# A change to a kernel

A Trainium2 kernel in raw Bass. Each change is traced through the code before it is run; then its result is given, and at the end why.

## The inputs

From the reference program:

~~~python
kernel_name = 'mk_decoder_preln_d1_seqx_r8_05e152'
~~~

The reference program's inputs, by name, type and shape:

~~~text
x: float32 [32, 128, 128]
ctx_1024: float32 [32, 128, 128]
L0_attn_w_qkv: float32 [384, 128]
L0_attn_w_out: float32 [128, 128]
L0_xattn_Wq: float32 [128, 128]
L0_xattn_bq: float32 [128]
L0_xattn_Wk: float32 [128, 128]
L0_xattn_bk: float32 [128]
L0_xattn_Wv: float32 [128, 128]
L0_xattn_bv: float32 [128]
L0_xattn_Wo: float32 [128, 128]
L0_xattn_bo: float32 [128]
L0_ffn_gate_w: float32 [128, 8]
L0_ffn_w1: float32 [8, 128, 512]
L0_ffn_w2: float32 [8, 512, 128]
~~~

## The kernel

This version passes the check below. Parts that the changes do not touch are left out, as marked.

~~~python
import math
from itertools import zip_longest
import numpy as np
import concourse.bass as bass
from concourse import mybir
P = 128
B = 32
HEADS, HD = 16, 8
BLK = 32
NBLK = P // BLK
# ... lines 11 to 18 stand in the diff
MASKED = -1e30
E, F, TOPK = 8, 512, 2
FC = F // P
TOKENS = B * P
CAP = TOKENS + P
ROW = P + 4
BLOCKS = (TOKENS * TOPK + E * (P - 1)) // P
# ... lines 26 to 41 stand in the diff
    c[:, C_IDENT:C_IDENT + P] = np.eye(P)
    inv = (1.0 / np.float32(10000.0) ** (np.arange(0, HD, 2, dtype=np.float32) / np.float32(HD))).astype(np.float32)
    ang = (np.arange(P, dtype=np.float32)[:, None] * inv[None, :]).astype(np.float32)
    cos, sin = np.cos(ang).astype(np.float32), np.sin(ang).astype(np.float32)
# ... lines 46 to 69 stand in the diff
        c[p, C_REGION:C_REGION + E] = np.arange(E) * CAP
    return c
def build(nc, x_in, ctxT_in, consts_in, wself_in, wcross_in, cols_in, rows_in, gate_in, w1_in, w2_in, out):
    from contextlib import ExitStack
    F32, BF16, I32, U32 = mybir.dt.float32, mybir.dt.bfloat16, mybir.dt.int32, mybir.dt.uint32
    ALU, ACT, AX = mybir.AluOpType, mybir.ActivationFunctionType, mybir.AxisListType
    ctx = ExitStack()
    with ctx:
        def sb(name, shape, dt=F32):
            return ctx.enter_context(nc.sbuf_tensor(name, shape, dt))
        def pb(name):
            return ctx.enter_context(nc.psum_tensor(name, [P, 512], F32))
        def sem(name):
            return ctx.enter_context(nc.semaphore(name))
# ... lines 84 to 89 left out
        cols = sb("cols", [P, 2])
        rows = sb("rows", [P, 2 * P])
        gate = sb("gate", [P, E])
        w1 = sb("w1", [P, E * F])
# ... lines 94 to 100 stand in the diff
        mean_var = sb("mean_var", [P, 2, 2])
        eps = sb("eps", [P, 1])
# ... lines 103 to 106 left out
        xnT = sb("xnT", [P, 2, P])
        ctxT = sb("ctxT", [P, 2, P])
# ... lines 109 to 129 stand in the diff
        logits = sb("logits", [P, 2, E])
        top = sb("top", [P, 2, 8])
        top_at = sb("top_at", [P, 2, 8], U32)
        top_atf = sb("top_atf", [P, 2, TOPK])
# ... lines 134 to 148 left out
        skip = sb("skip", [P, E])
        past = sb("past", [P, 2, E])
# ... lines 151 to 158 stand in the diff
        gotT = sb("gotT", [P, 2, P])
# ... lines 160 to 166 stand in the diff
        s_consts, s_wself, s_w = sem("constants_loaded"), sem("self_weights_loaded"), sem("weights_loaded")
        s_moe_w = sem("expert_weights_loaded")
        s_const = sem("constants_made")
        s_zero = sem("buffers_cleared")
        s_ctx = [sem(f"ctx_loaded{i}") for i in range(2)]
        s_stats, s_mv, s_ve, s_rstd = sem("stats_made"), sem("mean_var_made"), sem("var_eps_made"), sem("rstd_made")
        s_xn, s_xTraw, s_xT = sem("xn_made"), sem("xT_in_psum"), sem("xT_made")
        s_bo = sem("bo_added")
# ... lines 175 to 182 stand in the diff
        s_aTraw, s_aT, s_proj, s_res = sem("attT_in_psum"), sem("attT_made"), sem("proj_in_psum"), sem("x_updated")
        s_st3, s_xn3, s_x3Traw, s_x3T = sem("stats3_made"), sem("xn3_made"), sem("x3T_in_psum"), sem("x3T_made")
        s_rows, s_gate, s_ratio = sem("rows_filled"), sem("gate_in_psum"), sem("ratio_made")
        s_choose, s_onehot, s_placed = sem("choosing_steps"), sem("onehot_made"), sem("places_in_psum")
        s_place, s_slot, s_begun = sem("placing_steps"), sem("slots_made"), sem("begin_moved")
# ... lines 188 to 196 left out
        s_sum, s_sum_pool, s_out = sem("results_added"), sem("results_added_by_pool"), sem("out_written")
        block = ctx.enter_context(nc.Block())
        def cv(at, n):
            return consts[:, at:at + n]
# ... lines 201 to 214 stand in the diff
        LAST = (B, B + 5)
        def emit(*steps_at_once):
# ... lines 217 to 233 left out
        def runs(h, c, lead):
            return not isinstance(h, int) or 0 <= c + lead < B
        def wait(eng, s, value):
            if not isinstance(value, int) or value > 0:
                eng.wait_ge(s, value)
        def plain(eng):
            eng.sem_inc(s_plain, 1)
# ... lines 241 to 256 left out
        def _(sp):
# ... lines 258 to 281 left out
            for t in range(B // CH):
                if t in POOL_CHUNKS:
                    sp.wait_ge(s_sum_pool, TOPK * (POOL_CHUNKS.index(t) + 1))
                else:
                    sp.wait_ge(s_sum, TOPK * (DVE_CHUNKS.index(t) + 1))
                sp.dma_start(ov[:, t * CH:(t + 1) * CH, :], xs[:, t * CH:(t + 1) * CH, :]).then_inc(s_out, 16)
            sp.wait_ge(s_out, 16 * (B // CH))
# ... lines 289 to 518 stand in the diff
                if not own and runs(h, c, 4):
                    nc.gpsimd.wait_ge(s_xn, count(4) + 1)
                    nc.gpsimd.tensor_tensor(x_of(TURN * h + (c + 4)), x_of(TURN * h + (c + 4)), rows[:, P:2 * P], ALU.add).then_inc(s_bo, 1)
                yield
# ... lines 523 to 536 left out
            def add_result(h, c):
                if runs(h, c, -1):
                    n = TURN * h + (c - 1 + base)
                    nc.vector.wait_ge(s_proj, n + 1)
                    if not own:
                        nc.vector.wait_ge(s_bo, n - base + 1)
                    nc.vector.tensor_tensor(x_of(TURN * h + (c - 1)), x_of(TURN * h + (c - 1)), p_proj, ALU.add).then_inc(s_res, 1)
            def normalise(h, c):
                norm_now, norm3_now = runs(h, c, 4), not own and runs(h, c, -2)
                if norm_now or norm3_now:
                    n = TURN * h + (c + 4 + base)
                    nc.vector.wait_ge(s_rstd, n + 1)
                    nc.vector.wait_ge(s_mv, n + 1)
                    if norm_now:
                        wait(nc.vector, s_xTraw, n - 1)
                        nc.vector.tensor_scalar(xn[:, c % 2, :], x_of(TURN * h + (c + 4)), mean_var[:, 0, 0:1], rstd[:, 0:1],
                                                    ALU.subtract, ALU.mult).then_inc(s_xn, 1)
                    if norm3_now:
                        wait(nc.vector, s_rows, TURN * h + (c - 5))
                        nc.vector.tensor_scalar(xn3[:, (c - 2) % 4, :], x_of(TURN * h + (c - 2)), mean_var[:, 1, 0:1], rstd[:, 1:2],
                                                    ALU.subtract, ALU.mult).then_inc(s_xn3, 1)
            def turn_qk(h, c):
                if not runs(h, c, 2):
                    return
# ... lines 561 to 570 stand in the diff
                def at(lead):
# ... lines 572 to 620 stand in the diff
                    wait(nc.vector, s_rstd, n)
                    if runs(h, c, 5):
                        if own and isinstance(h, int) and c == -1:
# ... lines 624 to 630 left out
                    if runs(h, c, 5):
                        nc.vector.wait_ge(s_stats, n + 1)
                        plain(nc.vector)
                        a = nc.vector.bn_aggr(mean_var[:, 0, :], stats[:, 0, :])
                    if not own and runs(h, c, -1):
                        nc.vector.wait_ge(s_st3, at(-1) + 1)
# ... lines 637 to 645 stand in the diff
        def choosing(h, c):
            if c % 2 == 0 and runs(h, c, -4):
                return True, TURN // 2 * h + (c - 4) // 2
            return False, None
        def placing(h, c):
            if c % 2 == 1 and runs(h, c, -5):
                return True, TURN // 2 * h + (c - 5) // 2
            return False, None
        def route_pe(h, c):
# ... lines 655 to 660 stand in the diff
                    wait(nc.tensor, s_choose, CHOOSE_STEPS * (TURN // 2 * h + (c - 5) // 2) + 1)
                t = (c - 3) % 2
                nc.tensor.matmul(p_logits[:, t * E:(t + 1) * E], x3T[:, :], gate[:, :], start=True, stop=True).then_inc(s_gate, 1)
            now, pair = placing(h, c)
            if now:
                nc.tensor.wait_ge(s_onehot, pair + 1)
                mm = nc.tensor.matmul(p_place, before_bf[:, :], onehot[:, :, :].rearrange("p g e -> p (g e)"), start=True, stop=False,
                                      skip_group_check=True)
                for g in range(2 * TOPK):
                    mm = nc.tensor.matmul(p_place[:, (g + 1) * E:], ones_bf[:, :],
# ... lines 671 to 680 left out
        def route_act(h, c):
            if runs(h, c, -2):
                n = TURN * h + (c - 2)
                nc.scalar.wait_ge(s_x3Traw, n + 1)
                wait(nc.scalar, s_gate, n)
                nc.scalar.copy(x3T[:, :], p_x3T).then_inc(s_x3T, 1)
# ... lines 687 to 856 left out
        def read_rows(h, c, lead, first=None):
# ... lines 858 to 909 left out
        def expert_pool(h, c, _):
            n = U * h + c
            if block_there(h, c, -1):
                slot = (c - 1) % U
                nc.gpsimd.wait_ge(s_y, n)
                plain(nc.gpsimd)
                nc.gpsimd.indirect_dma_start(out=results, out_offset=bass.IndirectOffsetOnAxis(ap=result_at[:, slot:slot + 1], axis=0),
                                             in_=weighted[:, slot, :], in_offset=None,
                                             bounds_check=TOPK * TOKENS - 1, oob_is_err=False).then_inc(s_back[slot], 16)
        kinds = [attention(0), attention(1)]
        @block.tensor
        def _(pe):
# ... lines 922 to 928 stand in the diff
            expert_steps(pe, expert_pe)
# ... lines 930 to 938 stand in the diff
            send_pads(act, range(E // 2, E))
            act.wait_ge(s_tab, 1)
            expert_steps(act, expert_act)
        @block.gpsimd
        def _(pool):
# ... lines 944 to 950 stand in the diff
        @block.vector
        def _(dve):
            nc.vector.memset(eps[:, :], EPS).then_inc(s_const, 1)
# ... lines 954 to 971 stand in the diff
            for t in range(2):
                for k in range(TOPK):
                    nc.vector.tensor_scalar(result_no[:, t, k:k + 1], rowno, float(k * TOKENS + t * P), None, ALU.add).then_inc(s_const, 1)
# ... lines 975 to 986 left out
    qkv, wo = f(i["L0_attn_w_qkv"]), f(i["L0_attn_w_out"])
    half = np.arange(P).reshape(HEADS, 2, HD // 2)[:, ::-1].reshape(-1)
    q, k, v = qkv[0:P], qkv[P:2 * P], qkv[2 * P:]
    order = np.concatenate([np.arange(b * BLK, (b + 1) * BLK) for b in BLOCK_ORDER])
# ... lines 991 to 1013 left out
~~~

## The check

Each version is built for the chip and then run in the instruction-level simulator with its race detector on. The run must end, and the outputs must be finite and agree with the reference within bounds. A version can fail by a data race, a semaphore race, a deadlock, NaN or inf, wrong values, a read of memory that it has not written, or a refusal by the build. The simulator fills memory that was never written with NaN and refuses most reads of bytes that still belong to an earlier tile. The race detector takes semaphore waits and drains, with what follows from them, as order. Queue order serves between TensorE's matmuls and transposes, except in the row-tile case below; on another engine it does not order a compute instruction's write after an earlier compute instruction's read, whatever the distance. It also counts as data races, when nothing orders them, two engines on one PSUM bank and 32-partition quadrant, reads included; two matmuls from different row tiles of one tiling mode into one bank and quadrant; and two Pool instructions in which different Q7 cores both read or both write the same 16 partitions, the cores being counted from each operand's start partition. A wait on an engine's compute instruction covers its earlier compute instructions. Most reads of SBUF or PSUM bytes last written under another tensor's name are refused, padding included.

## Change 1, to the kernel above

~~~diff
--- before.py
+++ after.py
@@ -11,8 +11,10 @@
 G = 4
 NG = HEADS // G
 WIN = 2 * BLK
-PAIRS = HEADS // 2
-VC = 2 * HD + 2
+CHUNKS = 2 * NG
+VD = HD + 1
+VROW = G * VD
+HALF = NG // 2
 SELF_WINDOW, CROSS_WINDOW = 32, 16
 SCALE = 1.0 / math.sqrt(HD)
 EPS = 1e-5
@@ -26,16 +28,14 @@
 U = 8
 C_IDENT = 0
 C_COS = C_IDENT + P
-C_SIN = C_COS + 2 * P
-C_MASKS = C_SIN + 2 * P
-C_HEAD = C_MASKS + 2 * WIN
-C_GROUP = C_HEAD + G
-C_BEFORE = C_GROUP + NG
+C_SIN = C_COS + P
+C_MASKS = C_SIN + P
+C_HEAD = C_MASKS + 4 * WIN
+C_BEFORE = C_HEAD + G
 C_IOTA = C_BEFORE + P
 C_ROWNO = C_IOTA + E
 C_REGION = C_ROWNO + 1
 C_END = C_REGION + E
-KEYS_OF = [(0, None), (0, 1), (2, 1), (2, 3)]
 BLOCK_ORDER = (0, 2, 1, 3)
 def shape_constants():
     c = np.zeros((P, C_END), np.float32)
@@ -46,24 +46,20 @@
     feat = np.arange(P) % HD
     cosT = cos.T[feat % (HD // 2)]
     sinT = sin.T[feat % (HD // 2)] * np.where(feat < HD // 2, -1.0, 1.0)[:, None]
-    order = np.concatenate([np.arange(b * BLK, (b + 1) * BLK) for b in BLOCK_ORDER])
-    c[:, C_COS:C_COS + P], c[:, C_COS + P:C_COS + 2 * P] = cosT, cosT[:, order]
-    c[:, C_SIN:C_SIN + P], c[:, C_SIN + P:C_SIN + 2 * P] = sinT, sinT[:, order]
-    for q in range(P):
-        for slot in range(2):
-            block = KEYS_OF[q // BLK][slot]
-            for k in range(BLK):
-                if block is None:
-                    own, cross = False, k < min(q + 1, CROSS_WINDOW - 1 - q)
+    c[:, C_COS:C_COS + P], c[:, C_SIN:C_SIN + P] = cosT, sinT
+    for first in range(2):
+        for q in range(BLK):
+            for k in range(WIN):
+                key, at = k - BLK, q
+                if first and key < 0:
+                    own, cross = False, k < min(at + 1, CROSS_WINDOW - 1 - at)
                 else:
-                    key = block * BLK + k
-                    own = key <= q and q - key < SELF_WINDOW
-                    cross = key <= q and q - key < CROSS_WINDOW and key - (q - CROSS_WINDOW + 1) <= q
+                    own = key <= at and at - key < SELF_WINDOW
+                    cross = key <= at and at - key < CROSS_WINDOW and (not first or key - (at - CROSS_WINDOW + 1) <= at)
                 for n, allowed in enumerate((own, cross)):
-                    c[q, C_MASKS + n * WIN + slot * BLK + k] = 0.0 if allowed else MASKED
+                    c[q::BLK, C_MASKS + (2 * n + first) * WIN + k] = 0.0 if allowed else MASKED
     for p in range(P):
         c[p, C_HEAD + (p // HD) % G] = 1.0
-        c[p, C_GROUP + p // (G * HD)] = 1.0
         c[p, C_BEFORE + p + 1:C_BEFORE + P] = 1.0
         c[p, C_IOTA:C_IOTA + E] = np.arange(E)
         c[p, C_ROWNO] = p
@@ -94,7 +90,7 @@
         w2 = sb("w2", [P, E * F])
         ident_bf = sb("ident_bf", [P, P], BF16)
         minus_ident_bf = sb("minus_ident_bf", [P, P], BF16)
-        masks_bf = sb("masks_bf", [P, 2 * WIN], BF16)
+        masks_bf = sb("masks_bf", [P, 2, 2, WIN], BF16)
         ones_bf = sb("ones_bf", [P, P], BF16)
         before_bf = sb("before_bf", [P, P], BF16)
         stats = sb("stats", [P, 2, 6])
@@ -109,21 +105,22 @@
         turned_cos = sb("turned_cos", [P, 2, P])
         turned_sin = sb("turned_sin", [P, 2, P])
         qk = sb("qk", [P, 2, P])
-        q_groups = sb("q_groups", [P, NG, P])
-        k_heads = sb("k_heads", [P, G, P + BLK])
+        k_heads = sb("k_heads", [P, G, BLK + P])
         shift = sb("shift", [P, HEADS], BF16)
-        peak = sb("peak", [P, HEADS])
-        lowered = sb("lowered", [P, HEADS, WIN])
-        probs = sb("probs", [P, HEADS * WIN])
-        probsT = sb("probsT", [P, PAIRS, P])
-        values = sb("values", [P, 4, NBLK, PAIRS, VC])
-        inv_sum = sb("inv_sum", [P, PAIRS, 2])
+        probs = sb("probs", [P, 2, 2, HEADS // 2, BLK])
+        probsT = sb("probsT", [P, CHUNKS, P])
+        values = sb("values", [P, 4, NBLK + 1, NG, G, VD])
+        inv_sum = sb("inv_sum", [P, HEADS, 1])
+        bvcol = sb("bvcol", [P, 1])
+        bv_out = sb("bv_out", [P, P])
         att = sb("att", [P, P])
         attT = sb("attT", [P, P])
-        p_scores = [pb("p_scores0"), pb("p_scores1")]
-        p_probsT = [pb("p_probsT0"), pb("p_probsT1")]
-        p_qk, p_v, p_att, p_misc = pb("p_qk"), pb("p_v"), pb("p_att"), pb("p_misc")
-        p_xT, p_attT, p_proj = p_misc[:, 0:P], p_misc[:, P:2 * P], p_misc[:, 2 * P:3 * P]
+        p_scores = ctx.enter_context(nc.psum_tensor("p_scores", [P, HEADS, P], F32))
+        p_probsT, p_qk, p_v_bank, p_att_bank = pb("p_probsT"), pb("p_qk"), pb("p_v_bank"), pb("p_att_bank")
+        p_v, p_xT, p_x3T, p_bvo = [p_v_bank[:, i * P:(i + 1) * P] for i in range(4)]
+        p_att, p_attT, p_proj = p_att_bank[:, 0:NG * VROW], p_att_bank[:, 160:160 + P], p_att_bank[:, 288:288 + P]
+        p_logits, p_place = p_att_bank[:, 416:416 + 2 * E], p_att_bank[:, 432:432 + (2 * TOPK + 1) * E]
+        p_total = p_place[:, 2 * TOPK * E:]
         row = sb("row", [P, 4, TOPK, ROW])
         xn3 = sb("xn3", [P, 4, P])
         x3T = sb("x3T", [P, P])
@@ -151,8 +148,7 @@
         block_sum = sb("block_sum", [P, 2])
         block_f = sb("block_f", [P, 2])
         block_tab = sb("block_tab", [P, 2, BLOCKS], I32)
-        p_x3T, p_block = p_qk[:, 3 * P:4 * P], p_probsT[0][:, 0:2 * P]
-        p_logits, p_place, p_total = p_att[:, 160:160 + 2 * E], p_att[:, 192:192 + (2 * TOPK + 1) * E], p_att[:, 192 + 2 * TOPK * E:192 + (2 * TOPK + 1) * E]
+        p_block = p_probsT[:, 0:2 * P]
         got = sb("got", [P, U, ROW])
         w1_now = sb("w1_now", [P, 2, F])
         w2_now = sb("w2_now", [P, 2, F])
@@ -160,7 +156,9 @@
         hidden = sb("hidden", [P, 2, F])
         weighted = sb("weighted", [P, U, P])
         result_at = sb("result_at", [P, U], U32)
-        p_gotT, p_hidden, p_y = [p_misc[:, 0:P], p_qk[:, 0:P]], p_scores, [p_att[:, 0:P], p_v[:, 0:P]]
+        p_hidden = [p_scores[:, i * G:(i + 1) * G, :].rearrange("p g k -> p (g k)") for i in range(2)]
+        p_gotT = [p_scores[:, i * G, :] for i in range(2, 4)]
+        p_y = [p_att_bank[:, 0:P], p_v]
         CH = 4
         back = sb("back", [P, B // CH, TOPK, CH, P])
         s_x = [sem(f"x_loaded{i}") for i in range(2)]
@@ -175,8 +173,7 @@
         s_qkraw, s_rot, s_qk = sem("qk_in_psum"), sem("rotary_parts"), sem("qk_made")
         s_spread = sem("qk_spread")
         s_scores, s_max, s_shifted = sem("scores_made"), sem("max_made"), sem("scores_shifted")
-        s_masked = sem("scores_masked_by_dve")
-        s_grouped = sem("q_grouped")
+        s_rows_w, s_bvo, s_bvo_sb, s_bias = sem("bias_rows_loaded"), sem("bv_out_in_psum"), sem("bv_out_made"), sem("out_bias_made")
         s_probs, s_pTraw, s_pT = sem("probs_made"), sem("probsT_in_psum"), sem("probsT_made")
         s_vraw, s_v = sem("v_in_psum"), sem("v_made")
         s_attraw, s_inv, s_att = sem("att_in_psum"), sem("sums_inverted"), sem("att_made")
@@ -201,14 +198,10 @@
         def x_of(n):
             return x[:, bass.ts(n, P)]
         ident = cv(C_IDENT, P)
-        def key_step(j):
-            first, second = KEYS_OF[j]
-            at = BLOCK_ORDER.index(first)
-            return at, (NBLK if second is None else BLOCK_ORDER.index(second)) - at
-        def pair_of_blocks(tile, j):
-            at, step = key_step(j)
-            v = tile.rearrange("p h (b k) -> p h b k", k=BLK)
-            return v[:, :, at:at + step + 1:step, :]
+        def natural(tile):
+            return tile.rearrange("p (lo hi k) -> p hi lo k", lo=2, k=BLK)
+        def group_cols(tile, g):
+            return tile.rearrange("p (r g d) -> p r g d", g=G, d=HD)[:, :, g, :]
         FIRST = -5
         TURN = 4
         LOOP_FROM = (2, 8)
@@ -289,230 +282,239 @@
         def attention(kind):
             base = B * kind
             own = kind == 0
-            act_groups = 3 if own else 2
             w = wself if own else wcross
             wq, wqr, wk, wkr, wv, wo = (
                 [w[:, i * P:(i + 1) * P] for i in range(6)] if own
                 else [w[:, 0:P], None, w[:, P:2 * P], None, w[:, 2 * P:3 * P], w[:, 3 * P:4 * P]])
-            def dve_masks(half):
-                return own and half == 1
             def exists(h, c, lead):
                 return not isinstance(h, int) or 0 <= base + c + lead < 2 * B
-            def take_values(eng, h, c):
-                if runs(h, c, 2):
-                    n = TURN * h + (c + 2 + base)
-                    slot = (c + 2) % 4
-                    eng.wait_ge(s_vraw, n + 1)
-                    wait(eng, s_attraw, n - 3)
-                    if n_is_first(n):
-                        eng.wait_ge(s_zero, 3)
-                    for t in range(2):
-                        for key_slot in range(2):
-                            lo = t * WIN + key_slot * BLK
-                            for v in range(2):
-                                js = [j for j in range(NBLK) if KEYS_OF[j][key_slot] == 2 * v + key_slot]
-                                src = p_v[lo:lo + BLK, v * P:(v + 1) * P].rearrange("p (m t d) -> p m t d", t=2, d=HD)[:, :, t, :]
-                                src = src.unsqueeze(1).to_broadcast([BLK, len(js), PAIRS, HD])
-                                dst = values[lo:lo + BLK, slot, js[0]:js[-1] + 1, :, t * HD:(t + 1) * HD]
-                                if own:
-                                    a = nc.scalar.copy(dst, src)
-                                else:
-                                    bv = rows[lo:lo + BLK, 0:P].rearrange("p (m t d) -> p m t d", t=2, d=HD)[:, :, t, :]
-                                    a = nc.vector.tensor_tensor(dst, src, bv.unsqueeze(1).to_broadcast([BLK, len(js), PAIRS, HD]), ALU.add)
-                    a.then_inc(s_v, 1)
-            def project(h, c):
-                if runs(h, c, -1):
-                    n = TURN * h + (c - 1 + base)
-                    nc.tensor.wait_ge(s_aT, n + 1)
-                    nc.tensor.matmul(p_proj, attT[:, :], wo, start=True, stop=True).then_inc(s_proj, 1)
+            def folds_bias(h, c):
+                return not own and isinstance(h, int) and c == FIRST
             def pe_step(h, c):
                 def at(lead):
                     return TURN * h + (c + lead)
                 def count(lead):
                     return TURN * h + (c + lead + base)
+                def v_bank_read():
+                    if exists(h, c, 1):
+                        wait(nc.tensor, s_v, count(1) + 1)
+                    if exists(h, c, 2):
+                        wait(nc.tensor, s_xT, count(2) + 1)
+                    if not own and runs(h, c, -3):
+                        nc.tensor.wait_ge(s_x3T, at(-3) + 1)
                 if runs(h, c, 1):
                     n = count(1)
-                    for r in range(NG):
-                        half = r // 2
-                        if r % 2 == 0:
-                            if n_of_self(n):
-                                wait(nc.tensor, s_masked if half else s_shifted, n if half else 2 * n - 1)
-                            else:
-                                wait(nc.tensor, s_probs, 2 * n - 1 + half)
-                            if not dve_masks(half):
-                                nc.tensor.matmul(p_scores[half][:, :], ident_bf[:, :],
-                                                 masks_bf[:, kind * WIN:(kind + 1) * WIN].unsqueeze(1).to_broadcast([P, HEADS // 2, WIN]),
+                    for half in range(2):
+                        wait(nc.tensor, s_probs, 2 * n - 1 + half)
+                        plain(nc.tensor)
+                        for r in range(2 * half, 2 * half + 2):
+                            for j in range(NBLK):
+                                nc.tensor.matmul(p_scores[j * BLK:(j + 1) * BLK, r * G:(r + 1) * G, 0:WIN],
+                                                 ident_bf[r * BLK:(r + 1) * BLK, r * BLK:(r + 1) * BLK],
+                                                 masks_bf[r * BLK:(r + 1) * BLK, kind, int(j == 0), :].unsqueeze(1).to_broadcast([BLK, G, WIN]),
                                                  start=True, stop=False, skip_group_check=True)
-                        if r == 0:
-                            nc.tensor.wait_ge(s_spread, n + 1)
-                            nc.tensor.wait_ge(s_grouped, n + 1)
-                        for j in range(NBLK):
-                            out_ = p_scores[r // 2][j * BLK:(j + 1) * BLK, (r % 2) * G * WIN:(r % 2 + 1) * G * WIN]
-                            mm = nc.tensor.matmul(out_, q_groups[:, r, j * BLK:(j + 1) * BLK],
-                                                  pair_of_blocks(k_heads[:, :, :], j),
-                                                  start=dve_masks(r // 2), stop=dve_masks(r // 2) or r % 2 == 1, skip_group_check=True)
-                        if r % 2 == 1:
-                            mm.then_inc(s_scores, 1)
+                    nc.tensor.wait_ge(s_spread, n + 1)
+                    plain(nc.tensor)
+                    for half in range(2):
+                        for r in range(2 * half, 2 * half + 2):
+                            for j in range(NBLK):
+                                mm = nc.tensor.matmul(p_scores[j * BLK:(j + 1) * BLK, r * G:(r + 1) * G, 0:WIN],
+                                                      qk[r * BLK:(r + 1) * BLK, 0, j * BLK:(j + 1) * BLK],
+                                                      k_heads[r * BLK:(r + 1) * BLK, :, j * BLK:j * BLK + WIN],
+                                                      start=False, stop=False, skip_group_check=True)
+                        mm.then_inc(s_scores, 1)
+                yield
+                if runs(h, c, 2):
+                    n = count(2)
+                    nc.tensor.wait_ge(s_xT, n + 1)
+                    wait(nc.tensor, s_qk, n)
+                    tokens = xnT[:, (c + 2) % 2, :]
+                    if own:
+                        nc.tensor.matmul(p_qk[:, 0:P], wq, tokens, start=True, stop=True)
+                        nc.tensor.matmul(p_qk[:, P:2 * P], wk, tokens, start=True, stop=True)
+                        nc.tensor.matmul(p_qk[:, 2 * P:3 * P], wqr, tokens, start=True, stop=True)
+                        nc.tensor.matmul(p_qk[:, 3 * P:4 * P], wkr, tokens, start=True, stop=True).then_inc(s_qkraw, 1)
+                    else:
+                        slot = (c + 2) % 2
+                        nc.tensor.matmul(p_qk[:, 0:P], wq, tokens, start=True, stop=True)
+                        nc.tensor.wait_ge(s_ctx[slot], 8 * TURN * h + 16 * ((c + 2) // 2 + 1))
+                        nc.tensor.matmul(p_qk[:, P:2 * P], wk, natural(ctxT[:, slot, :]), start=True, stop=True).then_inc(s_qkraw, 1)
                 yield
                 if runs(h, c, -1):
                     n = count(-1)
                     nc.tensor.wait_ge(s_att, n + 1)
                     wait(nc.tensor, s_aT, n)
                     wait(nc.tensor, s_res, n)
-                    if exists(h, c, 2):
-                        nc.tensor.wait_ge(s_xT, count(2) + 1)
                     nc.tensor.transpose(p_attT, att[:, :], ident).then_inc(s_aTraw, 1)
-                yield
-                if runs(h, c, 2):
-                    n = count(2)
-                    nc.tensor.wait_ge(s_xT, n + 1)
-                    wait(nc.tensor, s_qk, n)
-                    if not own and runs(h, c, -3):
-                        nc.tensor.wait_ge(s_x3T, at(-3) + 1)
-                    q_tokens = xnT[:, (c + 2) % 2, :].rearrange("p (lo hi k) -> p hi lo k", lo=2, k=BLK)
-                    if own:
-                        nc.tensor.matmul(p_qk[:, 0:P], wq, q_tokens, start=True, stop=True)
-                        nc.tensor.matmul(p_qk[:, P:2 * P], wk, xnT[:, (c + 2) % 2, :], start=True, stop=True)
-                        nc.tensor.matmul(p_qk[:, 2 * P:3 * P], wqr, q_tokens, start=True, stop=True)
-                        nc.tensor.matmul(p_qk[:, 3 * P:4 * P], wkr, xnT[:, (c + 2) % 2, :], start=True, stop=True).then_inc(s_qkraw, 1)
-                    else:
-                        slot = (c + 2) % 2
-                        nc.tensor.matmul(p_qk[:, 0:P], wq, q_tokens, start=True, stop=True)
-                        nc.tensor.wait_ge(s_ctx[slot], 8 * TURN * h + 16 * ((c + 2) // 2 + 1))
-                        nc.tensor.matmul(p_qk[:, P:2 * P], wk, ctxT[:, slot, :], start=True, stop=True).then_inc(s_qkraw, 1)
-                yield
-                if own:
-                    project(h, c)
-                else:
-                    route_pe(h, c)
                 yield
                 if runs(h, c, 0):
                     n = count(0)
-                    for m in range(PAIRS):
-                        if m % 4 == 0:
-                            nc.tensor.wait_ge(s_probs, 2 * n + 1 + m // 4)
-                            wait(nc.tensor, s_pT, 2 * n - 1 + m // 4)
-                        mm = nc.tensor.transpose(p_probsT[m // 4][:, (m % 4) * P:(m % 4 + 1) * P],
-                                                 probs[:, m * P:(m + 1) * P], ident)
-                        if m % 4 == 3:
-                            mm.then_inc(s_pTraw, 1)
-                if not own:
-                    project(h, c)
-                yield
-                if runs(h, c, 2):
-                    n = count(2)
-                    wait(nc.tensor, s_v, n)
-                    src = xnT[:, (c + 2) % 2, :] if own else ctxT[:, (c + 2) % 2, :]
-                    for v in range(2):
-                        for quarter in range(4):
-                            pos = BLOCK_ORDER.index(2 * v + quarter % 2)
-                            mm = nc.tensor.matmul(p_v[quarter * BLK:(quarter + 1) * BLK, v * P:(v + 1) * P],
-                                                  src[:, pos * BLK:(pos + 1) * BLK], wv, start=True, stop=True)
-                    mm.then_inc(s_vraw, 1)
-                yield
-                if not own and runs(h, c, 1):
+                    nc.tensor.wait_ge(s_probs, 2 * n + 1)
+                    wait(nc.tensor, s_pT, 2 * n)
+                    turn_probs(0).then_inc(s_pTraw, 1)
+                yield
+                if runs(h, c, 1):
                     n = count(1)
                     for half in range(2):
                         nc.tensor.wait_ge(s_max, 2 * n + 1 + half)
-                        mm = nc.tensor.matmul(p_scores[half][:, :], minus_ident_bf[:, :],
-                                              shift[:, half * 8:half * 8 + 8].unsqueeze(2).to_broadcast([P, 8, WIN]),
-                                              start=False, stop=True, skip_group_check=True)
+                        for r in range(2 * half, 2 * half + 2):
+                            mm = nc.tensor.matmul(p_scores[:, r * G:(r + 1) * G, 0:WIN], minus_ident_bf[:, :],
+                                                  shift[:, r * G:(r + 1) * G].unsqueeze(2).to_broadcast([P, G, WIN]),
+                                                  start=False, stop=True, skip_group_check=True)
                         mm.then_inc(s_shifted, 1)
                 yield
+                if runs(h, c, -1):
+                    nc.tensor.wait_ge(s_aT, count(-1) + 1)
+                if not own:
+                    route_pe(h, c)
+                if runs(h, c, -1):
+                    nc.tensor.matmul(p_proj, attT[:, :], wo, start=True, stop=True).then_inc(s_proj, 1)
+                yield
+                if runs(h, c, 0):
+                    n = count(0)
+                    nc.tensor.wait_ge(s_probs, 2 * n + 2)
+                    nc.tensor.wait_ge(s_pT, 2 * n + 1)
+                    turn_probs(1).then_inc(s_pTraw, 1)
+                yield
+                if runs(h, c, 2):
+                    v_bank_read()
+                    src = xnT[:, (c + 2) % 2, :] if own else ctxT[:, (c + 2) % 2, :]
+                    for b in range(NBLK):
+                        pos = b if own else BLOCK_ORDER.index(b)
+                        for g in range(G):
+                            mm = nc.tensor.matmul(p_v[g * BLK:(g + 1) * BLK, b * BLK:(b + 1) * BLK],
+                                                  src[:, pos * BLK:(pos + 1) * BLK], group_cols(wv, g), start=True, stop=True)
+                    mm.then_inc(s_vraw, 1)
+                if not own and runs(h, c, -2):
+                    n = at(-2)
+                    v_bank_read()
+                    nc.tensor.wait_ge(s_xn3, n + 1)
+                    nc.tensor.transpose(p_x3T, xn3[:, (c - 2) % 4, :], ident).then_inc(s_x3Traw, 1)
                 if runs(h, c, 3):
                     n = count(3)
+                    v_bank_read()
                     nc.tensor.wait_ge(s_xn, n + 1)
-                    wait(nc.tensor, s_xT, n)
-                    wait(nc.tensor, s_res, count(0) if exists(h, c, -1) else 0)
                     nc.tensor.transpose(p_xT, xn[:, (c + 3) % 2, :], ident).then_inc(s_xTraw, 1)
-                yield
-                if not own and runs(h, c, -2):
-                    n = at(-2)
-                    nc.tensor.wait_ge(s_xn3, n + 1)
-                    wait(nc.tensor, s_x3T, n)
-                    if runs(h, c, 2):
-                        nc.tensor.wait_ge(s_qk, count(2) + 1)
-                    nc.tensor.transpose(p_x3T, xn3[:, (c - 2) % 4, :], ident).then_inc(s_x3Traw, 1)
+                if folds_bias(h, c):
+                    v_bank_read()
+                    nc.tensor.matmul(p_bvo, bvcol[:, 0:1].to_broadcast([P, P]), wo, start=True, stop=True).then_inc(s_bvo, 1)
                 yield
                 if runs(h, c, 0):
                     n = count(0)
                     slot = c % 4
                     nc.tensor.wait_ge(s_v, n + 1)
                     wait(nc.tensor, s_att, n)
+                    wait(nc.tensor, s_res, n)
                     if not own:
                         route_bank(nc.tensor, h, c)
-                    for m in range(PAIRS):
-                        if m % 4 == 0:
-                            nc.tensor.wait_ge(s_pT, 2 * n + 1 + m // 4)
-                        for j in range(NBLK):
-                            mm = nc.tensor.matmul(p_att[j * BLK:(j + 1) * BLK, m * VC:(m + 1) * VC],
-                                                  probsT[:, m, j * BLK:(j + 1) * BLK], values[:, slot, j, m, :],
-                                                  start=True, stop=True)
+                    for r in range(NG):
+                        if r % HALF == 0:
+                            nc.tensor.wait_ge(s_pT, 2 * n + 1 + r // HALF)
+                        for ks in range(2):
+                            for j in range(NBLK):
+                                mm = nc.tensor.matmul(p_att[j * BLK:(j + 1) * BLK, r * VROW:(r + 1) * VROW],
+                                                      probsT[:, 4 * (r // HALF) + 2 * ks + r % HALF, j * BLK:(j + 1) * BLK],
+                                                      values[:, slot, j + ks, r, :, :],
+                                                      start=(ks == 0), stop=(ks == 1), skip_group_check=True)
                     mm.then_inc(s_attraw, 1)
+            def turn_probs(half):
+                for i in range(CHUNKS // 2):
+                    ks, r = i // 2, i % 2
+                    mm = nc.tensor.transpose(p_probsT[:, i * P:(i + 1) * P],
+                                             probs[:, half, ks, r * G:(r + 1) * G, :].rearrange("p g k -> p (g k)"), ident)
+                return mm
             def act_step(h, c):
+                def at(lead):
+                    return TURN * h + (c + lead)
                 def count(lead):
                     return TURN * h + (c + lead + base)
+                def v_bank_written():
+                    if exists(h, c, 2):
+                        wait(nc.scalar, s_vraw, count(2) + 1)
+                    if exists(h, c, 3):
+                        wait(nc.scalar, s_xTraw, count(3) + 1)
+                    if not own and runs(h, c, -2):
+                        nc.scalar.wait_ge(s_x3Traw, at(-2) + 1)
+                def copy_probsT(half):
+                    n = count(0)
+                    nc.scalar.wait_ge(s_pTraw, 2 * n + 1 + half)
+                    nc.scalar.copy(probsT[:, 4 * half:4 * half + 4, :],
+                                   p_probsT[:, :].rearrange("p (m q) -> p m q", q=P)).then_inc(s_pT, 1)
+                def exponent(half):
+                    n = count(1)
+                    nc.scalar.wait_ge(s_shifted, 2 * n + 1 + half)
+                    wait(nc.scalar, s_pTraw, 2 * n - 1 + half)
+                    nc.scalar.activation(probs[:, half, :, :, :].rearrange("p s h k -> p h s k"),
+                                         p_scores[:, half * 8:half * 8 + 8, 0:WIN].rearrange("p h (s k) -> p h s k", s=2),
+                                         ACT.Exp, scale=SCALE).then_inc(s_probs, 1)
+                if not own and runs(h, c, 2):
+                    n = count(2)
+                    nc.scalar.wait_ge(s_qkraw, n + 1)
+                    wait(nc.scalar, s_spread, n)
+                    wait(nc.scalar, s_scores, 2 * n)
+                    nc.scalar.activation(qk[:, 1, :], p_qk[:, P:2 * P], ACT.Identity, bias=cols[:, 1:2])
+                    nc.scalar.activation(qk[:, 0, :], p_qk[:, 0:P], ACT.Identity, bias=cols[:, 0:1]).then_inc(s_qk, 1)
+                yield
                 if runs(h, c, -1):
                     n = count(-1)
                     nc.scalar.wait_ge(s_aTraw, n + 1)
                     wait(nc.scalar, s_proj, n)
                     nc.scalar.copy(attT[:, :], p_attT).then_inc(s_aT, 1)
                 yield
-                if not own and runs(h, c, 2):
-                    n = count(2)
-                    nc.scalar.wait_ge(s_qkraw, n + 1)
-                    wait(nc.scalar, s_spread, n)
-                    nc.scalar.activation(qk[:, 1, :], p_qk[:, P:2 * P], ACT.Identity, bias=cols[:, 1:2])
-                    nc.scalar.activation(qk[:, 0, :], p_qk[:, 0:P], ACT.Identity, bias=cols[:, 0:1]).then_inc(s_qk, 1)
-                yield
                 if runs(h, c, 0):
-                    n = count(0)
-                    wait(nc.scalar, s_attraw, n)
-                    for half in range(2):
-                        nc.scalar.wait_ge(s_pTraw, 2 * n + 1 + half)
-                        nc.scalar.copy(probsT[:, 4 * half:4 * half + 4, :],
-                                       p_probsT[half][:, :].rearrange("p (m q) -> p m q", q=P)).then_inc(s_pT, 1)
+                    wait(nc.scalar, s_attraw, count(0))
+                    copy_probsT(0)
+                yield
+                if runs(h, c, 1):
+                    exponent(0)
+                yield
+                if runs(h, c, 0):
+                    copy_probsT(1)
+                yield
+                if runs(h, c, 1):
+                    exponent(1)
+                yield
+                if runs(h, c, 3):
+                    n = count(3)
+                    v_bank_written()
+                    wait(nc.scalar, s_vraw, n - 1)
+                    nc.scalar.copy(xnT[:, (c + 3) % 2, :], p_xT).then_inc(s_xT, 1)
+                if not own and runs(h, c, -2):
+                    v_bank_written()
+                    wait(nc.scalar, s_gate, at(-2))
+                    nc.scalar.copy(x3T[:, :], p_x3T).then_inc(s_x3T, 1)
                 if runs(h, c, 2):
                     n = count(2)
-                    nc.scalar.wait_ge(s_qk, n + 1)
-                    wait(nc.scalar, s_scores, 2 * n)
-                    for r in range(act_groups):
-                        a = nc.scalar.activation(q_groups[:, r, :], qk[:, 0, :], ACT.Identity, scale=cv(C_GROUP + r, 1))
-                    a.then_inc(s_grouped, 1)
-                yield
-                if runs(h, c, 1):
-                    n = count(1)
-                    for half in range(2):
-                        nc.scalar.wait_ge(s_shifted, 2 * n + 1 + half)
-                        wait(nc.scalar, s_pTraw, 2 * n - 1 + half)
-                        nc.scalar.activation(probs[:, half * 512:half * 512 + 512],
-                                             lowered[:, half * 8:half * 8 + 8, :].rearrange("p h k -> p (h k)") if own else p_scores[half][:, :],
-                                             ACT.Exp, scale=SCALE).then_inc(s_probs, 1)
-                yield
-                if runs(h, c, 3):
-                    n = count(3)
-                    nc.scalar.wait_ge(s_xTraw, n + 1)
-                    wait(nc.scalar, s_vraw, n - 1)
-                    nc.scalar.copy(xnT[:, (c + 3) % 2, :].rearrange("p (lo hi k) -> p lo hi k", lo=2, k=BLK),
-                                   p_xT.rearrange("p (hi lo k) -> p lo hi k", lo=2, k=BLK)).then_inc(s_xT, 1)
-                if own:
-                    take_values(nc.scalar, h, c)
-                else:
+                    slot = (c + 2) % 4
+                    v_bank_written()
+                    wait(nc.scalar, s_attraw, n - 3)
+                    if n_is_first(n):
+                        nc.scalar.wait_ge(s_zero, 6)
+                    for g in range(G):
+                        lo = g * BLK
+                        a = nc.scalar.copy(values[lo:lo + BLK, slot, 1:, :, g, 0:HD],
+                                           p_v[lo:lo + BLK, :].rearrange("p (b r d) -> p b r d", b=NBLK, d=HD))
+                    a.then_inc(s_v, 1)
+                if folds_bias(h, c):
+                    v_bank_written()
+                    nc.scalar.wait_ge(s_bvo, 1)
+                    nc.scalar.copy(bv_out[:, :], p_bvo).then_inc(s_bvo_sb, 1)
+                if not own:
                     fill_rows(h, c)
-                    route_act(h, c)
                     ratio_act(h, c)
             def pool_step(h, c):
                 def count(lead):
                     return TURN * h + (c + lead + base)
+                if folds_bias(h, c):
+                    nc.gpsimd.wait_ge(s_bvo_sb, 1)
+                    nc.gpsimd.tensor_tensor(rows[:, P:2 * P], rows[:, P:2 * P], bv_out[:, :], ALU.add).then_inc(s_bias, 1)
+                    nc.gpsimd.wait_ge(s_bias, 1)
                 if runs(h, c, 2):
                     n = count(2)
                     nc.gpsimd.wait_ge(s_qk, n + 1)
                     wait(nc.gpsimd, s_scores, 2 * n)
-                    nc.gpsimd.tensor_tensor(k_heads[:, :, 0:P], qk[:, 1:2, :].to_broadcast([P, G, P]),
-                                            cv(C_HEAD, G).unsqueeze(2).to_broadcast([P, G, P]), ALU.mult)
-                    nc.gpsimd.tensor_tensor(q_groups[:, act_groups:, :], qk[:, 0:1, :].to_broadcast([P, NG - act_groups, P]),
-                                            cv(C_GROUP + act_groups, NG - act_groups).unsqueeze(2).to_broadcast([P, NG - act_groups, P]),
-                                            ALU.mult).then_inc(s_spread, 1)
+                    nc.gpsimd.tensor_tensor(k_heads[:, :, BLK:], qk[:, 1:2, :].to_broadcast([P, G, P]),
+                                            cv(C_HEAD, G).unsqueeze(2).to_broadcast([P, G, P]), ALU.mult).then_inc(s_spread, 1)
                 if not own and (not isinstance(h, int) or c <= B):
                     route_pool(h, c, [c - 6])
                 yield
@@ -561,10 +563,10 @@
                 n = TURN * h + (c + 2 + base)
                 nc.vector.wait_ge(s_qkraw, n + 1)
                 wait(nc.vector, s_spread, n)
-                wait(nc.vector, s_grouped, n)
+                wait(nc.vector, s_scores, 2 * n)
                 pq = p_qk[:, :].rearrange("p (t f k) -> p t f k", t=2, f=2)
-                nc.vector.tensor_tensor(turned_cos[:, :, :], pq[:, 0], cv(C_COS, 2 * P).rearrange("p (f k) -> p f k", f=2), ALU.mult)
-                nc.vector.tensor_tensor(turned_sin[:, :, :], pq[:, 1], cv(C_SIN, 2 * P).rearrange("p (f k) -> p f k", f=2), ALU.mult).then_inc(s_rot, 1)
+                nc.vector.tensor_tensor(turned_cos[:, :, :], pq[:, 0], cv(C_COS, P).unsqueeze(1).to_broadcast([P, 2, P]), ALU.mult)
+                nc.vector.tensor_tensor(turned_sin[:, :, :], pq[:, 1], cv(C_SIN, P).unsqueeze(1).to_broadcast([P, 2, P]), ALU.mult).then_inc(s_rot, 1)
                 nc.vector.wait_ge(s_rot, n + 1)
                 nc.vector.tensor_tensor(qk[:, :, :], turned_cos[:, :, :], turned_sin[:, :, :], ALU.add).then_inc(s_qk, 1)
             def dve_step(h, c):
@@ -572,49 +574,20 @@
                     return TURN * h + (c + lead)
                 def count(lead):
                     return TURN * h + (c + lead + base)
-                if own and not runs(h, c, 1):
-                    normalise(h, c)
-                    turn_qk(h, c)
-                    add_result(h, c)
                 if runs(h, c, 1):
                     n = count(1)
                     for half in range(2):
-                        if own and half == 1:
-                            normalise(h, c)
-                            turn_qk(h, c)
-                            add_result(h, c)
                         nc.vector.wait_ge(s_scores, 2 * n + 1 + half)
                         wait(nc.vector, s_shifted, 2 * n - 1 + half)
-                        scores = p_scores[half][:, :].rearrange("p (h k) -> p h k", k=WIN)
-                        if dve_masks(half):
-                            wait(nc.vector, s_probs, 2 * n - 1 + half)
-                            nc.vector.tensor_tensor(lowered[:, half * 8:half * 8 + 8, :], scores,
-                                                    cv(C_MASKS + kind * WIN, WIN).unsqueeze(1).to_broadcast([P, 8, WIN]), ALU.add).then_inc(s_masked, 1)
-                            nc.vector.wait_ge(s_masked, n + 1)
-                            scores = lowered[:, half * 8:half * 8 + 8, :]
-                        nc.vector.tensor_reduce((peak if own else shift)[:, half * 8:half * 8 + 8], scores, AX.X, ALU.max).then_inc(s_max, 1)
-                        if own:
-                            nc.vector.wait_ge(s_max, 2 * n + 1 + half)
-                            wait(nc.vector, s_probs, 2 * n - 1 + half)
-                            nc.vector.tensor_tensor(lowered[:, half * 8:half * 8 + 8, :], scores,
-                                                    peak[:, half * 8:half * 8 + 8].unsqueeze(2).to_broadcast([P, 8, WIN]), ALU.subtract).then_inc(s_shifted, 1)
+                        nc.vector.tensor_reduce(shift[:, half * 8:half * 8 + 8], p_scores[:, half * 8:half * 8 + 8, 0:WIN],
+                                                AX.X, ALU.max).then_inc(s_max, 1)
+                if own:
+                    turn_qk(h, c)
+                add_result(h, c)
+                normalise(h, c)
                 if not own:
-                    normalise(h, c)
-                    add_result(h, c)
                     route_dve_bank(h, c)
-                    take_values(nc.vector, h, c)
                     route_dve(h, c)
-                yield
-                if runs(h, c, 0):
-                    n = count(0)
-                    nc.vector.wait_ge(s_attraw, n + 1)
-                    pairs = p_att[:, 0:PAIRS * VC].rearrange("p (m v) -> p m v", v=VC)
-                    nc.vector.reciprocal(inv_sum[:, :, :], pairs[:, :, 2 * HD:VC]).then_inc(s_inv, 1)
-                    nc.vector.wait_ge(s_inv, n + 1)
-                    wait(nc.vector, s_aTraw, n)
-                    nc.vector.tensor_tensor(att[:, :].rearrange("p (m t d) -> p m t d", t=2, d=HD),
-                                            pairs[:, :, 0:2 * HD].rearrange("p m (t d) -> p m t d", t=2),
-                                            inv_sum[:, :, :].unsqueeze(3).to_broadcast([P, PAIRS, 2, HD]), ALU.mult).then_inc(s_att, 1)
                 yield
                 if runs(h, c, 5) or (not own and runs(h, c, -1)):
                     n = count(5)
@@ -637,9 +610,17 @@
                         plain(nc.vector)
                         a = nc.vector.bn_aggr(mean_var[:, 1, :], stats[:, 1, :])
                     a.then_inc(s_mv, 1)
+                yield
+                if runs(h, c, 0):
+                    n = count(0)
+                    nc.vector.wait_ge(s_attraw, n + 1)
+                    heads = p_att.rearrange("p (h v) -> p h v", v=VD)
+                    nc.vector.reciprocal(inv_sum[:, :, :], heads[:, :, HD:VD]).then_inc(s_inv, 1)
+                    nc.vector.wait_ge(s_inv, n + 1)
+                    wait(nc.vector, s_aTraw, n)
+                    nc.vector.tensor_tensor(att[:, :].rearrange("p (h d) -> p h d", d=HD), heads[:, :, 0:HD],
+                                            inv_sum[:, :, :].to_broadcast([P, HEADS, HD]), ALU.mult).then_inc(s_att, 1)
             return pe_step, act_step, pool_step, dve_step
-        def n_of_self(n):
-            return (n.max_val if not isinstance(n, int) else n) <= B
         def n_is_first(n):
             return isinstance(n, int) and n == 0
         CHOOSE_STEPS, PLACE_STEPS = 6, 8
@@ -655,6 +636,8 @@
             n = TURN * h + (c - 3)
             if runs(h, c, -3):
                 nc.tensor.wait_ge(s_x3T, n + 1)
+                if isinstance(h, int) and c > B:
+                    nc.tensor.wait_ge(s_res, 2 * B)
                 if c % 2 == 0:
                     wait(nc.tensor, s_begun, TURN // 2 * h + (c - 4) // 2)
                 else:
@@ -922,7 +905,7 @@
             pe.wait_ge(s_consts, 16)
             pe.wait_ge(s_wself, 16)
             pe.wait_ge(s_const, 8)
-            pe.wait_ge(s_zero, 4)
+            pe.wait_ge(s_zero, 10)
             attend(pe, kinds[0][0], kinds[1][0])
             pe.wait_ge(s_slot, B // 2)
             table_pe()
@@ -930,9 +913,10 @@
         @block.scalar
         def _(act):
             act.dma_start(consts[:, :], consts_in).then_inc(s_consts, 16)
+            act.dma_start(rows[:, :], rows_in.partition_broadcast(P)).then_inc(s_rows_w, 16)
             act.dma_start(wcross[:, :], wcross_in).then_inc(s_w, 16)
             act.dma_start(cols[:, :], cols_in).then_inc(s_w, 16)
-            act.dma_start(rows[:, :], rows_in.partition_broadcast(P)).then_inc(s_w, 16)
+            act.dma_start(bvcol[:, :], rows_in[0:P].rearrange("(p o) -> p o", o=1)).then_inc(s_w, 16)
             act.dma_start(gate[:, :], gate_in).then_inc(s_w, 16)
             attend(act, kinds[0][1], kinds[1][1])
             nc.scalar.activation(hidden[0:1, 0, 0:1], eps[0:1, 0:1], ACT.Gelu)
@@ -944,7 +928,14 @@
             nc.gpsimd.memset(k_heads[:, :, :], 0.0).then_inc(s_zero, 1)
             pool.wait_ge(s_consts, 16)
             pool.wait_ge(s_const, 8)
-            pool.wait_ge(s_zero, 4)
+            pool.wait_ge(s_zero, 6)
+            pool.wait_ge(s_rows_w, 16)
+            for g in range(G):
+                lo = g * BLK
+                nc.gpsimd.tensor_scalar(values[lo:lo + BLK, :, 0, :, g, 0:HD],
+                                        group_cols(rows[lo:lo + BLK, 0:P], g).unsqueeze(1).to_broadcast([BLK, 4, NG, HD]),
+                                        -1.0, None, ALU.mult).then_inc(s_zero, 1)
+            pool.wait_ge(s_zero, 10)
             attend(pool, kinds[0][2], kinds[1][2])
             expert_steps(pool, expert_pool)
             add_results(pool, nc.gpsimd, POOL_CHUNKS, s_sum_pool)
@@ -954,18 +945,18 @@
             nc.vector.memset(minus_half[:, :], -0.5).then_inc(s_const, 1)
             nc.vector.memset(ones_bf[:, :], 1.0).then_inc(s_const, 1)
             nc.vector.memset(onehot[:, 2 * TOPK:, :], 0.0).then_inc(s_const, 1)
-            nc.vector.memset(values[:, :, :, :, :], 0.0).then_inc(s_zero, 1)
+            nc.vector.memset(values[:, :, :, :, :, :], 0.0).then_inc(s_zero, 1)
             dve.wait_ge(s_zero, 2)
-            every = values[:, :, :, :, :].rearrange("p s j m v -> p (s j m) v")
-            nc.vector.memset(every[0:WIN, :, 2 * HD:2 * HD + 1], 1.0).then_inc(s_zero, 1)
-            nc.vector.memset(every[WIN:P, :, 2 * HD + 1:VC], 1.0).then_inc(s_zero, 1)
+            every = values[:, :, :, :, :, :].rearrange("p s b r g v -> p (s b r) g v")
+            for g in range(G):
+                nc.vector.memset(every[g * BLK:(g + 1) * BLK, :, g, HD:VD], 1.0).then_inc(s_zero, 1)
             nc.vector.memset(mean_var[:, :, :], 1.0)
             nc.vector.memset(row[:, :, :, P + 2:ROW], 0.0)
             nc.vector.memset(pad_row[:, :], 0.0).then_inc(s_pads, 1)
             dve.wait_ge(s_consts, 16)
             nc.vector.tensor_copy(ident_bf[:, :], ident).then_inc(s_const, 1)
             nc.vector.tensor_scalar(minus_ident_bf[:, :], ident, -1.0, None, ALU.mult).then_inc(s_const, 1)
-            nc.vector.tensor_copy(masks_bf[:, :], cv(C_MASKS, 2 * WIN)).then_inc(s_const, 1)
+            nc.vector.tensor_copy(masks_bf[:, :, :, :].rearrange("p n f k -> p (n f k)"), cv(C_MASKS, 4 * WIN)).then_inc(s_const, 1)
             nc.vector.tensor_copy(before_bf[:, :], cv(C_BEFORE, P)).then_inc(s_const, 1)
             nc.vector.tensor_copy(begin[:, :], cv(C_REGION, E)).then_inc(s_const, 1)
             rowno = consts[:, C_ROWNO:C_ROWNO + 1]
~~~

### Trace

1. The hunks in order.
- Constants: `CHUNKS=8`, `VD=9`, `VROW=36`, `HALF=2`; `KEYS_OF` goes and cos/sin become single width.
- Masks become (kind, first block) × 64, repeated every 32 partitions.
- Buffers: `k_heads` gets its pad in front, `values` is [P,4,5,4,4,9], and `bvcol` and `bv_out` are new. `q_groups`, `lowered` and `peak` go.
- PSUM: `p_scores` takes four banks; `p_probsT`, `p_qk`, `p_v_bank` and `p_att_bank` take one each.
- Semaphores: `s_masked` and `s_grouped` go; `s_rows_w`, `s_bvo`, `s_bvo_sb` and `s_bias` come.
- The attention steps of three engines (PE, ACT and DVE) are reordered, with 32-row tiles for scores. `route_pe` gains a wait, `s_zero` rises to 10, and `rows` is loaded separately.

2. Space. `p_scores` is 16·128·4 = 8192 bytes, or four banks, and four more make eight. In the att bank, att is columns 0..143, attT 160..287, proj 288..415, logits 416..431 and place 432..471, below 512. `values` grows from 9216 to 11520 bytes, while `lowered` and `q_groups` free 6144. It fits.

3. Do row tiles meet in a bank? Mask and score matmuls for group r read partitions 32r..32r+31 and write heads 4r..4r+3, which is bank r. Row tile 0 goes only to bank 0 and row tile 3 only to bank 3. The mask's `start=True` clears bank r in quadrant j, and the later score matmul with `start=False` uses the same row tile, bank and quadrant. The shift matmul spans all rows but follows `s_max`, which follows `s_scores`. The next masks wait for `s_probs` 2n-1+half. No pair is unordered.

4. Are scores and masks right? `k_heads[:, g, t]` keeps one head of each group, so contraction over 32 partitions yields head 4r+g. Window j starts at column 32j, which is token 32(j-1) after the pad. The first block masks pad keys for self attention and allows k < min(q+1, 15-q) for cross, the old rule. `natural` turns positions (0,2,1,3) into block order. Values match the old mathematics.

5. Are the value rows right? `p_v[32g+k, 32b+(r,d)]` lands in `values[32g+k, slot, b+1, r, g, d]`, so the partition blocks are diagonal in g. `probsT` has partition g·32+k, and the contraction gives 9 columns per head including the sum. A real key lacks bv and the pad holds -bv. Adding bv@wo to the output bias restores v+bv on real keys and zero on pads, since probabilities sum to one. That agrees.

6. Initial counts. `s_zero` gets 1 from DVE and 1 from Pool, then four ones-memsets reach 6, then four Pool writes reach 10. Pool's four writes come only after the wait for 6, so that wait cannot be met by them. Different Q7 cores touch partitions 32..47 in the `k_heads` memset and in the g=1 write, but the wait for 6 lies between. Later Pool work follows the wait for 10. ACT writes blocks 1..4 and Pool block 0, so those are disjoint.

7. The v bank. At turn c PE waits for `s_v` of c+1, `s_xT` of c+2 and `s_x3T` of c-3: all ACT reads of turn c-1. ACT waits for `s_vraw` of c+2, `s_xTraw` of c+3 and `s_x3Traw` of c-2 before any read. First trips: c=-3 writes xT(0) alone; c=-2 waits `s_xT` 1. Last: c=30 waits `s_v` 64, and c=31 waits only `s_x3T`. These close.

8. The att bank. attT(c-1) follows `s_att`, issued after the DVE routing reads of turn c-1, and `s_res` for c-2. Route and proj follow `s_aT`. DVE reads proj after `s_proj`, and att(c) waits `s_res` and, for cross, `route_bank`. At c=33 there is no proj, and the new wait `s_res >= 64` covers the last proj read. Closed.

9. The single probsT bank. Half 1 waits for `s_pT` 2n+1 and half 0 of the next tile for 2n+2. ACT issues copy 0, exponent 0, copy 1, exponent 1. Exponent half h waits for `s_pTraw` 2(c+1)-1+h, so `probs` is read first. PE issues shift before the second transposition, so no cycle in a middle turn.

10. Write after read on DVE. Moving the att step after statistics removes `s_inv` from between `normalise` and `bn_aggr`, which overwrites `mean_var`. The line `wait_ge(s_stats, n + 1)` before `bn_aggr` remains; if, as the name says, DVE's statistics raise it, it covers `normalise`. The increment is in left-out lines. `qk` is protected by `s_scores` 2n in both `turn_qk` and ACT.

11. Kind overlap: own c=31 runs beside cross c=-1. PE issues shift for tile 32, which needs `s_max`, before own proj(30). DVE has own `add_result(30)` needing `s_proj` 31, and cross reductions for tile 32. If the cross part is emitted first, reductions precede `add_result` and nothing cycles; if the own part is first, they deadlock. The order lies in the omitted `emit` and `attend` lines.

12. Bias fold at own c=27, cross c=-5. PE writes `p_bvo` into the v bank with waits `s_v` 29 and `s_xT` 30. With cross first, it precedes v(29) and xT(30), whose semaphores guard ACT's reads, and ACT's bvo copy precedes `s_v` 30, on which PE waits next turn. With own first, ACT's xT copy could meet the bvo write. The same order that closes step 11 closes this. Pool waits `s_bvo_sb`, then `s_bias`, before using the new bias. Tile 28's `s_spread` was given at turn 26, so Pool's stall blocks nobody.

13. `bvcol` replaces `rows` in the four `s_w` loads, so the total stays 64. `rows` has `s_rows_w`, awaited by Pool, its only reader. The `s_w` wait is left out.

14. Weighing. All printed arithmetic, banks and counts agree. The riskiest new accesses are the bvo write in the shared v bank and the proj placed after shift. Both are sound when cross is emitted before own, and nothing printed establishes the contrary order. The forecast is a pass, with deadlock at the overlap as the main alternative.

Verdict before the run: it passes the check (chance of passing: 64 in 100).

### Result

The version failed with a data race.

~~~text
PsumBankConflict: PSUM bank conflict (core 0): Activation READ(p_v_bank) and the earlier PE WRITE(p_v_bank) both use PSUM bank 6, partitions 0-31, and nothing orders them: the earlier instruction is PE instruction #2818 and engine Activation is only synchronized with PE instructions through #2817.
Prior Instruction I-1328 :  PE Matmult wait:S[xT_made]>=30 out=[dt.float32@p_v_bank_set+384:[[512, 128], [1, 128]]] in=[dt.float32@wcross_set+384:[[512, 128], [1, 128]], dt.float32@bvcol_set:[[1, 128], [0, 128]]] start_tensor_calc=True stop_tensor_calc=True tile_size=(128, 128) tile_position=(0, 0)  update:S[bv_out_in_psum]++1
Current Instruction I-5361 : ACT TensorCopy wait:S[v_in_psum]>=29 out=[dt.float32@xnT_set:[[256, 128], [1, 128]]] in=[dt.float32@p_v_bank_set+128:[[512, 128], [1, 128]]]  update:S[xT_made]++1
~~~

## Trying a fix

Step 12's own-first case: ACT's wait s_xTraw 31 reaches PE #2817, while the bvo matmul is #2818. A repair must hold ACT's turn-27 reads for s_bvo and PE's turn-28 writes for s_bvo_sb, and emit step 11's cross reductions before own add_result.

~~~diff
--- before.py
+++ after.py
@@ -297,4 +297,6 @@
                     return TURN * h + (c + lead + base)
                 def v_bank_read():
+                    if own and isinstance(h, int) and c == B + FIRST + 1:
+                        nc.tensor.wait_ge(s_bvo_sb, 1)
                     if exists(h, c, 1):
                         wait(nc.tensor, s_v, count(1) + 1)
@@ -430,4 +432,6 @@
                     return TURN * h + (c + lead + base)
                 def v_bank_written():
+                    if own and isinstance(h, int) and c == B + FIRST:
+                        nc.scalar.wait_ge(s_bvo, 1)
                     if exists(h, c, 2):
                         wait(nc.scalar, s_vraw, count(2) + 1)
@@ -582,4 +586,5 @@
                         nc.vector.tensor_reduce(shift[:, half * 8:half * 8 + 8], p_scores[:, half * 8:half * 8 + 8, 0:WIN],
                                                 AX.X, ALU.max).then_inc(s_max, 1)
+                yield
                 if own:
                     turn_qk(h, c)
~~~

The bvo matmul's own waits ask only for ACT work of turn 26, and PE's waits ahead of it in turn 27 (`s_aT`, `s_pT`) ask for ACT copies issued before the held reads, so holding turn 27's ACT reads for it makes no cycle, and turn 28's PE writes then follow the bvo copy. The new DVE yield puts cross reductions 32 and 33 ahead of own add_result 30 and 31, if emit interleaves at yields, as is likely. A further fault in the cross routing or an unprinted line remains the main risk; a pass is moderately likely. Chance of passing: 66 in 100.

The patched version passed the check.

The pass confirms that the patched version is ordered and ends in simulation; it was not run on a chip. The first semaphore wait cures the fold's race with real order: it orders ACT's own reads of turn 27 after the fold's matmul, which is the reported pair. The second states that PE's writes of turn 28 come after ACT's read of `p_bvo`, an order that PE's wait for `s_aT` in turn 28 already gives. The word "must" before the patch is too strong: a repair that orders the fold's accesses in another way would also do. The `yield` answers the deadlock of step 11, which no run showed, and was not tested alone. That it helps rests on a guess at the left-out `emit`, as the forecast says with "likely".

## Why change 1 failed

The deciding rule is in the check and on the PSUM page of the Trainium skill: two engines on one bank and 32-partition quadrant need an order, even at disjoint columns. Before the change no fold stood in the v bank. `rows` held the bias, and DVE added it in `take_values`.

A chip would be harmed where the accesses overlap: that page measured a TensorE write against a ScalarE read raising `PSUM_COLLISION`, with colliding reads mostly wrong.

The trace in hindsight. Step 12 reached the exact hazard, then assumed cross first, while step 14 said that nothing printed establishes the contrary order. The printed `kinds = [attention(0), attention(1)]`, `attend(pe, kinds[0][0], kinds[1][0])` and `emit(*steps_at_once)` all point to own first, though the bodies of `emit` and `attend` are not printed. Step 7 also closed the v bank without the fold as a fourth writer: `v_bank_written()` names `s_vraw`, `s_xTraw` and `s_x3Traw`, but not `s_bvo`, and `v_bank_read()` does not name `s_bvo_sb`.

Step 11's deadlock is likely real too, though no run showed it; the race ended the run at an earlier turn. At own c=31, DVE's `add_result` needs `s_proj` 31. If the lists interleave at their yields, PE reaches that projection only after the cross shift, which needs `s_max` of tile 32, queued behind `add_result`. The patched version removes that order by a `yield` after the reductions, so that both kinds' reductions are issued first.

To carry over. When a one-time matmul is put into a PSUM bank whose helper waits guard recurring tiles, check that every access of another engine to the same bank and quadrants is ordered before or after it, and that the next write there waits for the read of its result. Where safety hangs on how two step lists interleave, follow the printed argument order and test the unfavourable order before forecasting a pass.
